# A change to a kernel

A Trainium2 kernel in raw Bass for eight cores. Each change is traced through the code before it is run; then its result is given, and at the end why.

## The inputs

From the reference program:

~~~python
kernel_name = 'mk_sandwich_d2_jaxref_r8_2bdd86'
~~~

The reference program's inputs, by name, type and shape, before any split over the cores:

~~~text
L0_attn_x: float32 [8, 512, 128]
L0_attn_Wq: float32 [128, 128]
L0_attn_gq: float32 [128]
L0_attn_bq: float32 [128]
L0_attn_Wk: float32 [128, 128]
L0_attn_gk: float32 [128]
L0_attn_bk: float32 [128]
L0_attn_Wv: float32 [128, 128]
L0_attn_gv: float32 [128]
L0_attn_bv: float32 [128]
L0_attn_Wp: float32 [128, 128]
L0_attn_bp: float32 [128]
L0_ffn_gate_w: float32 [16, 128]
L0_ffn_w1: float32 [16, 64, 128]
L0_ffn_w2: float32 [16, 128, 64]
L0_ffn_sfc1: float32 [256, 128]
L0_ffn_sfc2: float32 [256, 128]
L0_ffn_sfc3: float32 [128, 256]
L1_attn_W_Q: float32 [128, 128]
L1_attn_W_K: float32 [128, 128]
L1_attn_W_V: float32 [128, 128]
L1_attn_W_K_prime: float32 [128, 128]
L1_attn_W_O: float32 [128, 128]
L1_attn_alpha: float32 []
L1_ffn_wqkv: float32 [2, 128, 1536]
L1_ffn_q_scale: float32 [2, 64]
L1_ffn_k_scale: float32 [2, 64]
L1_ffn_wo: float32 [2, 512, 128]
L1_ffn_ln_g: float32 [2, 128]
L1_ffn_ln_b: float32 [2, 128]
L1_ffn_w1: float32 [2, 128, 682]
L1_ffn_b1: float32 [2, 682]
L1_ffn_w2: float32 [2, 341, 128]
L1_ffn_b2: float32 [2, 128]
~~~

## The kernel

This version passes the check below. Parts that the changes do not touch are left out, as marked.

~~~python
from contextlib import ExitStack
import numpy as np
import concourse.bass as bass
from concourse import mybir
ALU = mybir.AluOpType
ACT = mybir.ActivationFunctionType
AX = mybir.AxisListType
F32 = mybir.dt.float32
F32R = mybir.dt.float32r
BF16 = mybir.dt.bfloat16
U32 = mybir.dt.uint32
P = 128
B, N, D = 8, 512, 128
T = N // P
# ... lines 15 to 19 left out
NEG = -1e30
EXPERTS, HID_E, SHARED = 16, 64, 256
UNITS = SHARED // P + EXPERTS * HID_E // P
HEADS, HD = 16, 8
G = HEADS // 4
LAYERS, LH, LD = 2, 8, 64
INNER = LH * LD
PAIRS = LH // 2
BACK = 64
# ... lines 29 to 35 stand in the diff
            return ctx.enter_context(nc.sbuf_tensor(name, shape, dt))
        def signal(name):
            return ctx.enter_context(nc.semaphore(name))
        ps = ctx.enter_context(nc.psum_tensor("ps", [P, 8, 512], F32))
        arena = ctx.enter_context(nc.sbuf_tensor("arena", [P, 8192], F32))
        arena2 = ctx.enter_context(nc.sbuf_tensor("arena2", [P, TILES * (D + 1)], F32))
        def part(start, *dims, arena=arena):
            names = "abcdef"[:len(dims)]
            size = int(np.prod(dims))
            flat = arena[:, start:start + size]
            if len(dims) == 1:
                return flat
            return flat.rearrange(f"p ({' '.join(names)}) -> p {' '.join(names)}", **dict(zip(names, dims)))
        w0 = sb("w0", [P, 4, D])
        gb_sb = sb("gb_sb", [P, 6])
        bp_sb = sb("bp_sb", [P, D])
        gate_sb = sb("gate_sb", [P, EXPERTS])
# ... lines 53 to 61 stand in the diff
        wo_sb = sb("wo_sb", [P, LAYERS, PAIRS, D])
        lngb_sb = sb("lngb_sb", [P, LAYERS, 2])
        fw1_sb = sb("fw1_sb", [P, LAYERS, 2 * HID_F])
# ... lines 65 to 67 left out
        mats = sb("mats", [P, 4, P])
        ident, shift, carry, blocks = (mats[:, i, :] for i in range(4))
        ident_bf = sb("ident_bf", [P, P], BF16)
        sel_f = part(REST * D, 8, P)[0:3 * EXPERTS]
        sel = sb("sel", [3 * EXPERTS, 8, P], BF16)
        band_f = part(3 * 4 * N, 2, P)
        band = sb("band", [P, 2, P], BF16)
        small = sb("small", [P, 81])
        half_neg = small[:, 0:16]
        ident_r = sb("ident_r", [P, P], F32R)
        calm = sb("calm", [P, N], BF16)
# ... lines 79 to 85 stand in the diff
        xn_all = part(0, TILES, D + 1, arena=arena2)
        r_st = sb("r_st", [P, REST, 6])
# ... lines 88 to 91 left out
        wcov = part(0, 3, D)
# ... lines 93 to 95 left out
        sig = part(2048, 3, N, arena=arena2)
# ... lines 97 to 102 left out
        xT = sb("xT", [P, N])
# ... lines 104 to 122 left out
        disp_T = sb("disp_T", [3 * EXPERTS, N], BF16)
        act_h = sb("act_h", [P, 2, N])
# ... lines 125 to 134 stand in the diff
        oT = sb("oT", [P, N])
        rec = sb("rec", [P, T * 4])
        o_nrm = sb("o_nrm", [P, 2, T * 4, HD])
        att = o_rows
        sq = part(0, 2, INNER)
        ssq = sb("ssq", [P, 2, LH])
        rn = sb("rn", [P, T, 2, LH])
        ra = part(1024, LH, LD)
        rb = part(1536, LH, LD)
        qk_rows = part(2048, 2, INNER)
        v_rows = part(3072, T, D)
        qT = part(0, 2, PAIRS, P, arena=arena2)
        v_mix = part(1024, T, INNER, arena=arena2)
        rq = wa_sb[:, 0:2 * INNER // P, :].rearrange("p (i a) c -> p i (a c)", i=2)
        kT = sb("kT", [P, PAIRS, (T + 1) * P])
        v_loc = part(5120, T, INNER)
        rows_of = (y, o_rows, y)
        scratch = sb("scratch", [P, 1])
# ... lines 153 to 188 left out
        s_rows = signal("s_rows")
        s_turned = signal("s_turned")
# ... lines 191 to 212 left out
        s_hid = signal("s_hid")
        s_down = signal("s_down")
# ... lines 215 to 222 stand in the diff
        s_shift = signal("s_shift")
        s_sps = signal("s_sps")
        s_exp = signal("s_exp")
# ... lines 226 to 263 left out
        out_rows = out.rearrange("(t p) d -> p t d", p=P)
        FIRST_LOADS = [(mats[:], c_mat), (w0[:], wl0)]
# ... lines 266 to 274 stand in the diff
        FIRST_LOADED = 16 * len(FIRST_LOADS)
        LOADED = {use: 16 * len(loads) for use, loads in LOADS.items()}
        block = ctx.enter_context(nc.Block())
        STEPS = 2 * G
        STEP = 8
# ... lines 280 to 294 stand in the diff
        PROBS = 2
        WEIGH = TILE
# ... lines 297 to 302 left out
        H2 = N // 2
# ... lines 304 to 321 left out
        def tiles_before(k):
            return T * (k - 1) if k <= 2 else 2 * T + 2 * (k - 3)
# ... lines 324 to 326 left out
        def _(sp):
            def store_out():
                for h in range(2):
                    half = slice(2 * h, 2 * h + 2)
                    sp.wait_ge(s_final, h + 1)
                    sp.dma_start(out_rows[:, half, :], xc[:, half, :]).then_inc(s_out, 16)
            sp.dma_start(x_in[:, :, :], x[:, 0:T, :]).then_inc(p_own, 16)
            for c in range(CHUNKS):
                r = slice(c * CHUNK, (c + 1) * CHUNK)
                sp.dma_start(x_rest[:, r, :], x[:, T + c * CHUNK:T + (c + 1) * CHUNK, :]).then_inc(p_rest[c], 16)
# ... lines 337 to 342 stand in the diff
                    sp.dma_start(v_mix[0:64, t, :], v_loc[0:64, t, :]).then_inc(l_mix[t], 16)
                    if t + 1 < T:
                        sp.dma_start(v_mix[64:P, t + 1, :], v_loc[64:P, t, :]).then_inc(l_mix[t + 1], 16)
            store_out()
            sp.wait_ge(s_out, 32)
        @block.gpsimd
        def _(pool):
            pool.memset(calm[:, :], 0.0)
# ... lines 351 to 355 left out
            for c in range(CHUNKS):
# ... lines 357 to 360 left out
                pool.tensor_tensor(r_nm[:, r], r_mv[:, r, 0], r_rs[:, r], ALU.mult)
                pool.drain()
                pool.tensor_scalar(r_nm[:, r], r_nm[:, r], -1.0, None, ALU.mult).then_inc(p_rstd, 1)
# ... lines 364 to 368 left out
            pool.tensor_copy(sel[:, :, :], sel_f[:, :, :]).then_inc(c_moe, 1)
            for k in range(1, 3):
                pool.wait_ge(a_var, k)
                pool.tensor_tensor((ln_rs, ln_rs2)[k - 1][:, :], ln_ve[:, :], half_neg[:, 0:T], ALU.pow).then_inc(a_rstd, 1)
            pool.wait_ge(s_w["staged"], LOADED["staged"])
# ... lines 374 to 387 stand in the diff
                dst = ln_rs2 if k in (2, 4) else ln_rs
                pool.wait_ge(s_var, k)
                pool.tensor_tensor(dst[:, 0:m], ln_ve[:, 0:m], half_neg[:, 0:m], ALU.pow).then_inc(s_rstd, 1)
            pool.tensor_tensor(v_aug[:, :, :, :].rearrange("p t h c -> p (t h) c"),
                               one_at_hd.unsqueeze(1).to_broadcast([P, T * HEADS, 32]),
                               zero.unsqueeze(2).to_broadcast([P, T * HEADS, 32]), ALU.add).then_inc(s_vone, 1)
# ... lines 394 to 397 left out
            pool.tensor_copy(band[:, :, :], band_f[:, :, :])
            H = LD // 2
            for l in range(LAYERS):
                for i in range(2):
                    sc = qks_sb[:, l, i, :].unsqueeze(1).to_broadcast([P, T, LD])
                    pool.tensor_tensor(rot[:, l, 2 * i, :, :], rot_in[:, 2 * i, :, :], sc, ALU.mult)
# ... lines 404 to 415 left out
            def q_rows(l, t):
# ... lines 417 to 420 left out
                pool.tensor_tensor(qk_rows[:, 0, :], rq[:, 0, :], rq[:, 1, :], ALU.add).then_inc(l_qrow, 1)
# ... lines 422 to 445 left out
        def _(act):
            act.dma_start(small[:], c_small).then_inc(s_small, 16)
            for dst, src in FIRST_LOADS:
                act.dma_start(dst, src).then_inc(s_w0, 16)
# ... lines 450 to 452 left out
            act.copy(xT[:, :], ps[:, 0, :]).then_inc(p_cols, 1)
# ... lines 454 to 459 left out
            act.activation(cov[:, :], ps[:, 4, 0:D + 1], ACT.Copy, scale=1.0 / (B * N)).then_inc(p_cov, 1)
            act.wait_ge(p_h, 3)
            act.wait_ge(n_aff, 1)
            for i in (2, 0, 1):
                act.activation(sig[:, i, :], ps[:, 1 + i, :], ACT.Sigmoid,
                               bias=bn[:, 3, i:i + 1], scale=bn[:, 2, i:i + 1]).then_inc(s_sig, 1)
            act.wait_ge(a_turned, 1)
            act.copy(v_rows.rearrange("p t d -> p (t d)"), ps[:, 3, :]).then_inc(a_cols, 1)
            act.wait_ge(s_vvwps, 1)
            act.copy(vvw[:, :], ps[:, 4, P:2 * P]).then_inc(s_vvw, 1)
            def columns(k, dst):
                act.wait_ge(s_turned, k)
                act.copy(dst, ps[:, 0, :]).then_inc(s_cols, 1)
            act.wait_ge(a_turned, 2)
            act.copy(xT[:, :], ps[:, 0, :]).then_inc(a_cols, 1)
# ... lines 475 to 477 left out
            for n in range(UNITS):
                if n == 2:
                    act.wait_ge(s_dispps, 1)
                    act.copy(disp_T[:, :], ps[0:3 * EXPERTS, 5, :]).then_inc(s_dispT, 1)
                act.wait_ge(s_up, n + 1)
                if n >= 2:
# ... lines 484 to 495 stand in the diff
            def exps(e):
                w, jp = divmod(e, 2)
                if jp == 0 and w >= 3:
                    act.wait_ge(s_pv, 2 * (w - 2))
                for i in range(2):
                    m = 2 * e + i
# ... lines 502 to 509 stand in the diff
                .then_inc(s_vaug, 1)
            for k in range(BODIES):
                e, s, r = k - EXP_AFTER, k // STEP - 1, k % STEP
                if 0 <= e < EXPS:
# ... lines 514 to 521 stand in the diff
                        act.wait_ge(s_ops, s - 1)
                    act.copy(oT[:, :], ps[:, 6, :]).then_inc(s_oT, 1)
            columns(2, xT[:, :])
            act.wait_ge(s_zero, 1)
            act.wait_ge(s_w["local"], LOADED["local"])
            def columns_late(l, h):
                act.wait_ge(s_turned, turn_no(l, 0, h))
                act.copy(hT[0:64, H2 * h:H2 * h + H2], ps[0:64, sum_bank[h], H2:N])
                w = H2 - h
                act.copy(hT[64:P, H2 * h + 1:H2 * h + 1 + w], ps[64:P, sum_bank[h], H2:H2 + w])\
                    .then_inc(s_cols, 1)
            def normed_columns(l, h):
                act.wait_ge(s_turned, turn_no(l, 1, h))
                act.activation(xT[:, H2 * h:H2 * h + H2], ps[:, sum_bank[h], 0:H2], ACT.Identity,
                               bias=lngb_sb[:, l, 1:2], scale=lngb_sb[:, l, 0:1]).then_inc(s_cols, 1)
            def gelu(l, h, c):
# ... lines 538 to 541 left out
                act.activation(act_h[0:m, i % 2, 0:H2], ps[0:m, up_bank[h] + c % 2, 0:H2], ACT.Gelu,
                               bias=fb1_sb[0:m, l, 1, c:c + 1]).then_inc(f_act, 1)
# ... lines 544 to 550 left out
            def values(l, t):
                i = l * T + t + 1
                act.wait_ge(l_qkv, 3 * i)
                act.copy(v_loc[:, t, :], ps[:, 2, :]).then_inc(l_v, 1)
# ... lines 555 to 559 left out
            def turned_q(l, t):
                act.wait_ge(l_qps, l * T + t + 1)
                act.copy(qT[:, t % 2, :, :].rearrange("p a n -> p (a n)"), ps[:, 6, :]).then_inc(l_qT, 1)
            def turned_probs(l, t, e):
# ... lines 564 to 566 left out
                act.copy(l_pT[:, e, :, :].rearrange("p a n -> p (a n)"), ps[:, 5 + e, :]).then_inc(l_pT_in, 1)
            def exps(l, t, e):
# ... lines 569 to 571 left out
                for a in range(PAIRS):
                    h = 2 * a + e
                    last = act.activation(l_p[:, h, :], ps[:, 3 + e, a * P:(a + 1) * P], ACT.Exp,
                                          bias=l_nb[:, h:h + 1], scale=l_sc[:, t % 2, h:h + 1])
                last.then_inc(l_exp, 1)
            def heads_out(l, t):
                act.wait_ge(l_pv, l * T + t + 1)
                act.copy(l_oT[:, :, :].rearrange("p a n -> p (a n)"), ps[:, 7, :]).then_inc(l_o, 1)
# ... lines 580 to 620 left out
        def _(dve):
            H = LD // 2
            def moments(src, var):
# ... lines 624 to 629 left out
                dve.tensor_scalar(ln_ve[:, :], ln_mv[:, :, 1], EPS, None, ALU.add).then_inc(var, 1)
            def normed(src, dst, rows=None):
                for t in range(T):
                    tile = dve.tensor_scalar(dst[:, t, :], src[:, t, :], ln_mv[:, t, 0:1], ln_rs2[:, t:t + 1],
                                             ALU.subtract, ALU.mult)
                    if rows:
                        tile.then_inc(rows, 1)
                dve.drain()
            def residual_norm(k, src, x_old, shifted, x_new, dst, var, rstd, rows):
# ... lines 639 to 650 left out
                dve.tensor_tensor(ln_ve[:, :], ln_ve[:, :], x_vk[:, :], ALU.add).then_inc(var, 1)
# ... lines 652 to 669 left out
            def rest_stats(c):
# ... lines 671 to 678 left out
                dve.tensor_scalar(r_ve[:, r], r_mv[:, r, 1], EPS, None, ALU.add).then_inc(p_var, 1)
            dve.wait_ge(p_rstd, 1)
            for t in range(T):
                dve.tensor_scalar(xn_all[:, t, 0:D], x_in[:, t, :], ln_mv[:, t, 0:1], ln_rs[:, t:t + 1],
                                  ALU.subtract, ALU.mult).then_inc(p_rows, 1)
# ... lines 684 to 686 left out
            for t in range((CHUNKS - 1) * CHUNK, REST):
                dve.tensor_scalar(xn_all[:, T + t, 0:D], x_rest[:, t, :], r_rs[:, t:t + 1], r_nm[:, t:t + 1],
                                  ALU.mult, ALU.add).then_inc(p_last, 1)
# ... lines 690 to 692 left out
            dve.tensor_tensor(wcov[:, :, :], ps[:, 5, 0:3 * D].rearrange("p (i d) -> p i d", i=3), w0[:, 0:3, :],
                              ALU.mult).then_inc(p_prod, 1)
# ... lines 695 to 701 left out
            dve.tensor_scalar(bn[:, 0, :], bn[:, 0, :], 0.0, EPS, ALU.max, ALU.add).then_inc(n_var, 1)
# ... lines 703 to 707 left out
            dve.tensor_tensor(bn[:, 3, :], bn[:, 4, :], bn[:, 0, :], ALU.subtract).then_inc(n_aff, 1)
            dve.wait_ge(s_vvps, 1)
            dve.tensor_tensor(vv[:, :], ps[:, 4, 0:P], blocks, ALU.mult).then_inc(s_vv, 1)
            dve.wait_ge(s_sig, 3)
            dve.tensor_tensor(sig[:, 0, :], sig[:, 0, :], sig[:, 1, :], ALU.mult).then_inc(s_qk, 1)
# ... lines 713 to 717 left out
            def rows_ready(tiles):
                dve.drain().then_inc(s_rows, tiles)
# ... lines 720 to 725 left out
            dve.tensor_tensor(top_d[:, :], top_v[:, :, 1], top_v[:, :, 0], ALU.subtract).then_inc(s_top, 1)
# ... lines 727 to 737 left out
            for i in range(2):
                dve.tensor_tensor(disp[:, 2 + i, :, :], disp[:, i, :, :],
                                  top_w[:, i, :].unsqueeze(2).to_broadcast([P, T, EXPERTS]), ALU.mult)
            dve.drain()
            dve.tensor_tensor(disp[:, 0, :, :], disp[:, 2, :, :], disp[:, 3, :, :], ALU.add)
# ... lines 743 to 746 left out
            dve.tensor_tensor(disp[:, 1, :, :], disp[:, 0, :, :], disp_p[:, :, 0:E], ALU.subtract)
# ... lines 748 to 750 left out
            dve.tensor_tensor(disp_p[:, :, 2 * E:3 * E], disp[:, 1, :, :], disp_p[:, :, E:2 * E], ALU.subtract)\
                .then_inc(s_disp, 1)
            for n in range(UNITS):
                dve.wait_ge(s_silu, n + 1)
                if n >= 2:
                    dve.wait_ge(s_down, n - 1)
                dve.tensor_tensor(hid[:, n % 2, :], ps[:, 3 + n % 2, :], act_h[:, n % 2, :], ALU.mult)\
# ... lines 758 to 779 stand in the diff
                g, a = divmod(s, 2)
                dve.wait_ge(s_ops, s + 1)
                o = ps[:, 7, :].rearrange("p (u c) -> p u c", c=32)
                dve.reciprocal(rec[:, :], o[:, :, HD])
                dve.drain()
                dve.scalar_tensor_tensor(o_nrm[:, a, :, :], o[:, :, 0:HD], alpha_sb[:, a:a + 1],
                                         rec[:, :].unsqueeze(2).to_broadcast([P, T * 4, HD]), ALU.mult, ALU.mult)\
                    .then_inc(s_onrm, 1)
                dve.drain()
                if a == 1:
# ... lines 790 to 804 stand in the diff
            dve.wait_ge(s_lout, 1)
            residual_norm(3, ps[:, 1, :].rearrange("p (t d) -> p t d", t=T), xb, o_rows, xc, y, s_var, s_rstd, s_rows)
            def half_moments(l, h):
# ... lines 808 to 815 left out
                dve.tensor_scalar(ln_ve[:, 0:2], ln_mv[:, 0:2, 1], EPS, None, ALU.add).then_inc(s_var, 1)
            def half_normed(l, h):
                dve.wait_ge(s_rstd, half_norm_no(l, h))
                for i in range(2):
                    for dst, src in ((xn[:, 2 * h + i, 0:64], rows_of[l][:, 2 * h + i, 0:64]),
# ... lines 821 to 823 left out
                    last.then_inc(s_rows, 1)
                dve.drain()
            def hidden(l, h, c):
# ... lines 827 to 830 left out
                dve.scalar_tensor_tensor(hid[0:m, i % 2, 0:H2], ps[0:m, up_bank[h] + c % 2, H2:N],
                                         fb1_sb[0:m, l, 0, c:c + 1], act_h[0:m, i % 2, 0:H2],
                                         ALU.add, ALU.mult).then_inc(f_hid, 1)
            def ff_rows(l, h):
                src, dst = (v[:, 2 * h:2 * h + 2, :] for v in (rows_of[l], rows_of[l + 1]))
# ... lines 836 to 851 left out
            def rotated(l, t, c):
# ... lines 853 to 857 left out
                src = ps[:, c, :].rearrange("p (h d) -> p h d", d=LD)
# ... lines 859 to 866 left out
                else:
                    dve.drain()
                    dve.tensor_tensor(ra[:, :, :], ra[:, :, :], rb[:, :, :], ALU.add).then_inc(l_kread, 1)
# ... lines 870 to 880 left out
            def local_max(l, t, e):
# ... lines 882 to 886 left out
                dve.tensor_tensor(l_nb[:, r], l_mx[:, r], l_sc[:, t % 2, r], ALU.mult).then_inc(l_max, 1)
# ... lines 888 to 893 left out
            def last_moments(h):
# ... lines 895 to 900 left out
                dve.tensor_scalar(ln_ve[:, 0:2], ln_mv[:, 0:2, 1], EPS, None, ALU.add).then_inc(s_var, 1)
            def last_added(h):
# ... lines 903 to 908 left out
                dve.tensor_tensor(xc[:, half, :], xc[:, half, :], xn[:, half, :], ALU.add).then_inc(s_final, 1)
# ... lines 910 to 915 left out
            for l, n in timetable():
# ... lines 917 to 940 left out
                if n in HALF_START:
                    dve.drain()
                    half_moments(l, HALF_START.index(n))
                if n - 1 in HALF_START:
                    half_normed(l, HALF_START.index(n - 1))
# ... lines 946 to 953 left out
                if l == LAYERS - 1:
                    if n in HALF_DONE:
                        last_moments(HALF_DONE.index(n))
                    if n - 1 in HALF_DONE:
# ... lines 958 to 965 stand in the diff
                return last
            def stir(bank, times):
                for _ in range(times):
                    pe.matmul(ps[:, bank, :], calm[:, 0:P], calm[:, :], start=True, stop=True)
# ... lines 970 to 975 left out
            turn(xn_all[:, :, 0:D], ps[:, 0, :], p_rows).then_inc(p_turned, 1)
# ... lines 977 to 979 left out
            for i in range(3):
                pe.matmul(ps[:, 1 + i, :], w0[:, i, :], xT[:, :], start=True, stop=True).then_inc(p_h, 1)
# ... lines 982 to 1004 left out
            stir(0, 3)
# ... lines 1006 to 1009 left out
            stir(0, 1)
            pe.wait_ge(s_vv, 1)
            pe.matmul(ps[:, 4, P:2 * P], vv[:, :], w0[:, 3, :], start=True, stop=True).then_inc(s_vvwps, 1)
            stir(0, 1)
            pe.wait_ge(s_vvw, 1)
            pe.wait_ge(s_qk, 1)
            for t in range(T):
                last = pe.matmul(ps[:, 3, t * P:(t + 1) * P], sig[:, 0, t * P:(t + 1) * P], vvw[:, :],
# ... lines 1018 to 1024 stand in the diff
            pe.wait_ge(a_var, 2)
            stir(0, 5)
            turn(xn, ps[:, 0, :], a_rows).then_inc(a_turned, 1)
            stir(7, 2)
# ... lines 1029 to 1031 left out
            for t in range(T):
                last = pe.matmul(ps[:, 6, t * EXPERTS:(t + 1) * EXPERTS], xT[:, t * P:(t + 1) * P], gate_sb[:, :],
                                 start=True, stop=True)
            last.then_inc(s_logit, 1)
            def down(n):
                pe.wait_ge(s_hid, n + 1)
                for t in range(T):
                    last = pe.matmul(ps[:, 7, t * P:(t + 1) * P], hid[:, n % 2, t * P:(t + 1) * P], wd_sb[:, n, :],
                                     start=(n == 0 and t == 0), stop=(n == UNITS - 1), skip_group_check=True)
                last.then_inc(s_down, 1)
            for n in range(UNITS):
# ... lines 1043 to 1050 left out
                pe.matmul(ps[:, 1 + n % 2, :], wa_sb[:, n, :], xT[:, :], start=True, stop=True)
                if n < 2:
                    last = pe.matmul(ps[:, 3 + n % 2, :], wu_sb[:, n, :], xT[:, :], start=True, stop=True)
                else:
                    if n == 2:
                        pe.wait_ge(s_dispT, 1)
                    last = pe.matmul(ps[:, 3 + n % 2, :], sel[:, n - 2, :], disp_T[:, :], start=True, stop=True)
# ... lines 1058 to 1061 left out
            stir(0, 8)
            pe.wait_ge(s_var, 1)
            stir(0, 10)
# ... lines 1065 to 1092 stand in the diff
                                     start=False, stop=True, skip_group_check=True)
                last.then_inc(s_mps, 1)
            def scores_for_exps(m):
                w, j = divmod(m, 4)
                s, kt = divmod(w, 4)
# ... lines 1098 to 1100 left out
                if 3 <= m < ALL_FIVE + 3:
                    pe.wait_ge(s_exp, m - 2)
# ... lines 1103 to 1109 stand in the diff
                half = slice(h * (N // 2), (h + 1) * (N // 2))
                pe.wait_ge(s_exp, 4 * w + 4)
                if kt == 0 and h == 0 and s >= 1:
                    pe.wait_ge(s_oT, s)
                for j in range(4):
                    last = pe.matmul(ps[32 * j:32 * j + 32, 6, half], v_aug[:, kt, 4 * (s // 2) + j, :],
                                     prob[:, w % 3, j, half], start=(kt == 0 and h == 0), stop=(kt == T - 1),
                                     skip_group_check=True)
                last.then_inc(s_pv, 1)
            def turn_output(s):
                pe.wait_ge(s_oT, s + 1)
# ... lines 1121 to 1133 stand in the diff
                for i in range(2):
                    if k < EXPS:
# ... lines 1136 to 1141 stand in the diff
                    stir(5, 2)
                if 3 <= e < EXPS + 3:
                    weigh((e - 3) // 2, (e - 3) % 2)
                if r == 0 and 0 <= s < STEPS:
# ... lines 1146 to 1155 stand in the diff
                    free = (s_onrm, s)
            stir(2, 8)
            turn_rows(2, att)
# ... lines 1159 to 1165 stand in the diff
            pe.wait_ge(s_var, 3)
            stir(2, 10)
            pe.wait_ge(s_var, 4)
            stir(2, 5)
            def turn_half(l, what, h):
                k = turn_no(l, what, h)
                src = (rows_of[l], xn)[what]
                for i in range(2):
                    pe.wait_ge(s_rows, tiles_before(k) + i + 1)
                    o = H2 * (1 - what) + P * i
                    last = pe.transpose(ps[:, sum_bank[h], o:o + P], src[:, 2 * h + i, :], ident)
                last.then_inc(s_turned, 1)
# ... lines 1178 to 1183 left out
            def turn_q_or_k(l, t, c):
                i = l * T + t + 1
                rows, turned = ((l_qrow, l_qps), (l_krow, l_kps))[c]
                pe.wait_ge(rows, i)
# ... lines 1188 to 1216 left out
            def local_weigh(l, t):
# ... lines 1218 to 1221 left out
                for a in range(PAIRS):
                    for w in range(2):
                        for e in range(2):
                            h, q = 2 * a + e, slice(64 * w, 64 * w + 64)
                            last = pe.matmul(ps[64 * e:64 * e + 64, 7, a * P + 64 * w:a * P + 64 * w + 64],
                                             (v_mix, v_loc)[w][:, t, h * LD:(h + 1) * LD], l_pT[:, e, a, q],
                                             start=(a == 0 and w == 0), stop=(a == PAIRS - 1 and w == 1),
                                             skip_group_check=True)
# ... lines 1230 to 1262 left out
            def ff_down(l, h, c):
                i, m = chunk_no(l, h, c), FF[c][1]
                pe.wait_ge(f_hid, i + 1)
                for t in range(2):
                    last = pe.matmul(ps[:, sum_bank[h], t * P:(t + 1) * P], hid[0:m, i % 2, t * P:(t + 1) * P],
                                     fw2_sb[0:m, l, c, :], start=(c == 0 and t == 0), stop=(c == 2),
                                     skip_group_check=True)
# ... lines 1270 to 1326 left out
def rotary_tables():
    half = np.arange(0, LD, 2, dtype=np.float32)
    inv_freq = (np.float32(1.0) / np.float32(10000.0) ** (half / np.float32(LD))).astype(np.float32)
    t = np.arange(N, dtype=np.float32)
    freqs = (t[:, None] * inv_freq[None, :]).astype(np.float32)
    freqs = np.concatenate([freqs, freqs], axis=-1)
    base = (half + np.float32(0.4 * LD)) / np.float32(1.4 * LD)
    power = (t - N // 2) / np.float32(32.0)
    scale = base[None, :] ** power[:, None]
    scale = np.concatenate([scale, scale], axis=-1)
    sign = np.where(np.arange(LD) < LD // 2, -1.0, 1.0).astype(np.float32)
    cos, sin = np.cos(freqs), np.sin(freqs) * sign
    tables = np.stack([cos * scale, sin * scale, cos / scale, sin / scale])
    return tables.astype(np.float32).reshape(4, T, P, LD).transpose(2, 0, 1, 3)
def constants():
    mats = np.zeros((P, 4, P), np.float32)
    mats[:, 0] = np.eye(P)
    mats[:, 1] = np.eye(P, k=1)
    mats[P - 1, 2, 0] = 1.0
    mats[:, 3] = np.kron(np.eye(HEADS), np.ones((HD, HD))) * HD ** -0.5
    sel = np.zeros((3 * EXPERTS, 8, P), np.float32)
    for e in range(EXPERTS):
        sel[e::EXPERTS, e // 2, HID_E * (e % 2):HID_E * (e % 2) + HID_E] = 1.0
    q, c = np.arange(BACK)[:, None], np.arange(BACK)[None, :]
    own, back = c <= q, c >= q
    later = np.concatenate([back, own], axis=1)
    seen = np.stack([np.concatenate([np.concatenate([own, back & some], axis=1), later], axis=0)
                     for some in (True, False)], axis=1)
    band = np.where(seen, 0.0, NEG)
    small = np.zeros((P, 81), np.float32)
    small[:, 48 + HD] = 1.0
# ... lines 1358 to 1368 stand in the diff
    i = {k: np.asarray(v) for k, v in inputs.items()}
    L0, F0, L1, F1 = "L0_attn_", "L0_ffn_", "L1_attn_", "L1_ffn_"
    def cat(parts, axis=1):
        return np.concatenate(parts, axis=axis)
    def rows(v, shape):
        return np.broadcast_to(v, shape)
    fb1 = np.zeros((LAYERS, 2, 3 * P), np.float32)
    fb1[:, :, 0:HID_F] = i[F1 + "b1"].reshape(LAYERS, 2, HID_F)
    fw2 = np.zeros((LAYERS, 3 * P, D), np.float32)
    fw2[:, 0:HID_F] = i[F1 + "w2"]
    arrays = {
        "wl0": np.stack([i[L0 + w].T for w in ("Wq", "Wk", "Wv", "Wp")], axis=1),
        "gb": np.stack([i[L0 + w] for w in ("gq", "bq", "gk", "bk", "gv", "bv")], axis=1),
        "bp": rows(i[L0 + "bp"], (P, D)),
# ... lines 1383 to 1387 left out
        "wl1": np.stack([i[L1 + w].T for w in ("W_Q", "W_K", "W_K_prime", "W_V", "W_O")], axis=1),
        "alpha": rows(i[L1 + "alpha"].reshape(1, 1), (P, 1)),
        "wqkv": i[F1 + "wqkv"].reshape(LAYERS, D, 3, INNER).transpose(1, 0, 2, 3),
        "qks": rows(np.stack([i[F1 + "q_scale"], i[F1 + "k_scale"]], axis=1)[None], (P, LAYERS, 2, LD)),
        "wo": i[F1 + "wo"].reshape(LAYERS, PAIRS, P, D).transpose(2, 0, 1, 3),
        "lngb": np.stack([i[F1 + "ln_g"], i[F1 + "ln_b"]], axis=1).transpose(2, 0, 1),
        "fw1": i[F1 + "w1"].transpose(1, 0, 2),
        "fb1": fb1.reshape(LAYERS, 2, 3, P).transpose(3, 0, 1, 2),
# ... lines 1396 to 1402 stand in the diff
    cores = []
    for c in range(B):
# ... lines 1405 to 1407 left out
    args = [nc.dram_tensor(k, a.shape, mybir.dt.from_np(a.dtype), kind="ExternalInput").ap()
            for k, a in cores[0].items()]
    args.append(nc.dram_tensor("out", (N, D), F32, kind="ExternalOutput").ap())
# ... lines 1411 to 1413 left out
~~~

## The check

Each version is built for the chip and then run in the instruction-level simulator with its race detector on. The run must end, and the outputs must be finite and agree with the reference within bounds. A version can fail by a data race, a semaphore race, a deadlock, NaN or inf, wrong values, a read of memory that it has not written, or a refusal by the build. The simulator fills memory that was never written with NaN and refuses most reads of bytes that still belong to an earlier tile. The race detector takes semaphore waits and drains, with what follows from them, as order. Queue order serves between TensorE's matmuls and transposes, except in the row-tile case below; on another engine it does not order a compute instruction's write after an earlier compute instruction's read, whatever the distance. It also counts as data races, when nothing orders them, two engines on one PSUM bank and 32-partition quadrant, reads included; two matmuls from different row tiles of one tiling mode into one bank and quadrant; and two Pool instructions in which different Q7 cores both read or both write the same 16 partitions, the cores being counted from each operand's start partition. A wait on an engine's compute instruction covers its earlier compute instructions. Most reads of SBUF or PSUM bytes last written under another tensor's name are refused, padding included.

## Change 1, to the kernel above

~~~diff
--- before.py
+++ after.py
@@ -29,7 +29,7 @@
 HID_F = 341
 FF = [(0, 128), (128, 128), (256, HID_F - 256)]
 def build(nc, x, wl0, gb, bp, gate, ew_a, ew_u, ew_d, wl1, alpha, wqkv, qks, wo, lngb, fw1, fb1, fw2, fb2,
-          c_mat, c_sel, c_band, c_small, c_rot, out):
+          c_mat, c_sel, c_band, c_small, c_rot, c_place, out):
     ctx = ExitStack()
     with ctx:
         def sb(name, shape, dt=F32):
@@ -53,9 +53,9 @@
         wa_sb = sb("wa_sb", [P, UNITS, P])
         wu_sb = sb("wu_sb", [P, 2, P])
         wd_sb = sb("wd_sb", [P, UNITS, D])
-        w1_in = part(3 * 4 * N + 1408, 3, D)
-        w1_sb = sb("w1_sb", [P, 2, D])
-        waug = sb("waug", [P, 3, G, 4, 4, HD])
+        w1_sb = sb("w1_sb", [P, 5, D])
+        place_in = part(3 * 4 * N + 1408, 4, P)
+        place = sb("place", [P, 4, P], F32R)
         alpha_sb = sb("alpha_sb", [P, 2])
         wqkv_sb = sb("wqkv_sb", [P, LAYERS, 3, INNER])
         qks_sb = sb("qks_sb", [P, LAYERS, 2, LD])
@@ -79,7 +79,7 @@
         iota = small[:, 16:32]
         one_at_hd, zero = small[:, 48:80], small[:, 80:81]
         one = small[:, 17:18]
-        q_low, k_low, kp_low, k_one, kp_one = (small[:, 32 + i:33 + i] for i in range(5))
+        k_ones = small[:, 32:34]
         rot_in = part(3 * 4 * N + 384, 4, T, LD)
         rot = sb("rot", [P, LAYERS, 4, T, LD])
         x_rest = part(0, REST, D)
@@ -125,10 +125,11 @@
         hid = sb("hid", [P, 2, N])
         cov = hid[:, 1, 0:D + 1]
         vv, vvw = hid[:, 0, 0:D], hid[:, 0, D:2 * D]
-        rnd = sb("rnd", [P, 2, N], F32R)
-        q_max = sb("q_max", [P, 2, N], F32R)
+        near = sb("near", [P, 3, N], F32R)
+        left = sb("left", [P, 3, N], F32R)
+        q_max = sb("q_max", [P, G, N], F32R)
         q_exp = sb("q_exp", [P, 2, N], F32R)
-        kk = sb("kk", [P, 2, 2, N], F32R)
+        kk = sb("kk", [P, G, 2, N], F32R)
         v_aug = sb("v_aug", [P, T, HEADS, 32])
         mx = sb("mx", [P, 2, T, P], F32R)
         prob = part(0, 3, 4, N)
@@ -215,8 +216,12 @@
         s_vps = signal("s_vps")
         s_vaug = signal("s_vaug")
         s_proj = signal("s_proj")
-        s_rnd = signal("s_rnd")
-        s_part = signal("s_part")
+        s_ones = signal("s_ones")
+        s_near = signal("s_near")
+        s_placed = signal("s_placed")
+        s_first = signal("s_first")
+        s_left = signal("s_left")
+        s_spread = [[signal(f"s_spread{g}{kind}") for kind in range(3)] for g in range(G)]
         s_aps = signal("s_aps")
         s_amax = signal("s_amax")
         s_mps = signal("s_mps")
@@ -266,9 +271,9 @@
         LOADS = {
             "norm": [(gb_sb[:], gb), (bp_sb[:], bp)],
             "moe": [(gate_sb[:], gate), (sel_f, c_sel), (wa_sb[:], ew_a), (wu_sb[:], ew_u), (wd_sb[:], ew_d)],
-            "staged": [(band_f, c_band), (rot_in, c_rot), (qks_sb[:], qks), (w1_in, wl1[:, 0:3, :]),
+            "staged": [(band_f, c_band), (rot_in, c_rot), (qks_sb[:], qks), (place_in, c_place),
                        (alpha_sb[:, 0:1], alpha)],
-            "heads": [(w1_sb[:], wl1[:, 3:5, :])],
+            "heads": [(w1_sb[:], wl1)],
             "local": [(wqkv_sb[:], wqkv), (wo_sb[:], wo),
                       (lngb_sb[:], lngb), (fw1_sb[:], fw1), (fb1_sb[:], fb1), (fw2_sb[:], fw2), (fb2_sb[:], fb2)],
         }
@@ -280,15 +285,13 @@
         EXP_AFTER = STEP + 2
         EXPS = STEP * STEPS
         BODIES = EXPS + EXP_AFTER + 6
-        PROJECT_IN = {2: 2}
-        for g in range(1, G):
-            PROJECT_IN |= {16 * g - 12: 3 * g, 16 * g - 5: 3 * g + 1, 16 * g + 2: 3 * g + 2}
         ALL_FIVE = -(-2 * (EXPS - EXP_AFTER) // 3) * 3
         def exp_bank(m):
             return m % 3 if m < ALL_FIVE else (m - ALL_FIVE) % 5
         KINDS = (1, 0, 2)
-        def proj_bank(i):
-            return i if i < 2 else 7
+        TERMS = ((0, 0, 1), (0, 1, 0), (0, 1, 0))
+        KIND_BANK = (0, 1, 1)
+        SPREAD = 16 * 3
         TILE = 4
         PROJECT = -2 * TILE
         TURN = PROJECT + 5
@@ -337,6 +340,19 @@
             for use, loads in LOADS.items():
                 for dst, src in loads:
                     sp.dma_start(dst, src).then_inc(s_w[use], 16)
+            def spread(g, kind):
+                dst = q_max[:, g, :] if kind == 0 else kk[:, g, kind - 1, :]
+                for r in range(3):
+                    src = (near, left)[TERMS[kind][r]]
+                    sp.dma_start(dst[r:P:4, :].bitcast(F32), src[32 * g:32 * g + 32, kind, :].bitcast(F32))\
+                        .then_inc(s_spread[g][kind], 16)
+            sp.wait_ge(s_ones, 1)
+            sp.wait_ge(s_near, 3)
+            sp.wait_ge(s_left, 3)
+            spread(0, 2)
+            for g in range(1, G):
+                for kind in KINDS:
+                    spread(g, kind)
             for l in range(LAYERS):
                 for t in range(T):
                     sp.wait_ge(l_v, l * T + t + 1)
@@ -374,14 +390,14 @@
             pool.wait_ge(s_disp, 1)
             pool.memset(mx[:, :, :, :].bitcast(F32), 0.0)
             pool.tensor_copy(ident_r[:, :], ident)
-            pool.memset(waug[:, :, :, :, :, :], 0.0)
+            pool.tensor_copy(place[:, :, :], place_in[:, :, :])
+            pool.memset(q_max[:, :, :].bitcast(F32), 0.0)
+            for a in range(2):
+                pool.tensor_copy(kk[:, :, a, :], k_ones[:, a:a + 1].unsqueeze(2).to_broadcast([P, G, N]))
             pool.drain()
             pool.memset(hT[64:P, 0:1], 0.0)
             pool.drain().then_inc(s_zero, 1)
-            for i in range(3):
-                for r in range(3):
-                    pool.tensor_copy(waug[:, i, :, :, r, :],
-                                     w1_in[:, i, :].rearrange("p (g j d) -> p g j d", g=G, d=HD))
+            pool.drain().then_inc(s_ones, 1)
             pool.tensor_scalar(alpha_sb[:, 1:2], alpha_sb[:, 0:1], -1.0, 1.0, ALU.mult, ALU.add)
             pool.drain().then_inc(c_heads, 1)
             def rstd(k, m=T):
@@ -484,12 +500,9 @@
                     act.wait_ge(s_hid, n - 1)
                 act.activation(act_h[:, n % 2, :], ps[:, 1 + n % 2, :], ACT.Silu).then_inc(s_silu, 1)
             columns(1, xT[:, :])
-            def rounded(i):
-                act.wait_ge(s_proj, i + 1)
-                if i >= 2:
-                    act.wait_ge(s_part, i - 1)
-                act.activation(rnd[:, i % 2, :], ps[:, proj_bank(i), :], ACT.Identity,
-                               bias=(0.0, k_one, kp_one)[KINDS[i % 3]]).then_inc(s_rnd, 1)
+            def rounded(kind):
+                act.wait_ge(s_proj, KINDS.index(kind) + 1)
+                act.copy(near[:, kind, :], ps[:, KIND_BANK[kind], :]).then_inc(s_near, 1)
             def shifts(s):
                 act.wait_ge(s_mps, s + 1)
                 act.copy(q_exp[:, s % 2, :], ps[:, 7, :]).then_inc(s_shift, 1)
@@ -502,8 +515,17 @@
                     act.wait_ge(s_sps, m + 1)
                     act.activation(prob[:, w % 3, 2 * jp + i, :], ps[:, exp_bank(m), :], ACT.Exp,
                                    scale=HD ** -0.5).then_inc(s_exp, 1)
-            for i in range(2):
-                rounded(i)
+            def placed(i):
+                act.wait_ge(s_placed, i + 1)
+                dst = (kk[:, 0, 0, :], q_max[:, 0, :])[i]
+                act.activation(dst, ps[:, (2, 6)[i], :], ACT.Identity, bias=(k_ones[:, 0:1], 0.0)[i]).then_inc(s_first, 1)
+            rounded(KINDS[0])
+            rounded(KINDS[1])
+            act.wait_ge(s_ones, 1)
+            placed(0)
+            placed(1)
+            rounded(KINDS[2])
+            act.activation(scratch[:, :], zero, ACT.Exp)
             act.wait_ge(s_vone, 1)
             act.wait_ge(s_vps, 1)
             act.copy(v_aug[:, :, :, 0:HD], ps[:, 7, :].rearrange("p (t h d) -> p t h d", t=T, d=HD))\
@@ -514,8 +536,6 @@
                     exps(e)
                 if r == 0 and 0 <= s < STEPS:
                     shifts(s)
-                if k in PROJECT_IN:
-                    rounded(PROJECT_IN[k])
                 if r == 4 and s >= 1:
                     act.wait_ge(s_pv, 8 * s)
                     if s >= 2:
@@ -758,22 +778,16 @@
                     .then_inc(s_hid, 1)
             dve.wait_ge(s_down, UNITS)
             residual_norm(1, ps[:, 7, :].rearrange("p (t d) -> p t d", t=T), xa, o_rows, xb, xn, s_var, s_rstd, s_rows)
-            def parts(i):
-                g, kind = i // 3, KINDS[i % 3]
-                dve.wait_ge(s_rnd, i + 1)
-                if kind == 0 and g >= 2:
-                    dve.wait_ge(s_mps, 2 * (g - 1))
-                if kind and g >= 2:
-                    dve.wait_ge(s_exp, 2 * STEP * (2 * (g - 2) + kind))
-                dst = q_max[:, g % 2, :] if kind == 0 else kk[:, g % 2, kind - 1, :]
-                dve.scalar_tensor_tensor(dst, rnd[:, i % 2, :], (q_low, k_low, kp_low)[kind],
-                                         ps[:, proj_bank(i), :], ALU.mult, ALU.add).then_inc(s_part, 1)
+            def remainder(kind):
+                dve.wait_ge(s_near, KINDS.index(kind) + 1)
+                dve.tensor_tensor(left[:, kind, :], ps[:, KIND_BANK[kind], :], near[:, kind, :].bitcast(F32), ALU.subtract)\
+                    .then_inc(s_left, 1)
             def maxima(n):
                 s, qt, j = n // 16, n // 4 % 4, n % 4
                 if s >= 2 and n % 16 == 0:
                     dve.wait_ge(s_mps, s - 1)
                 dve.wait_ge(s_aps, n + 1)
-                c = 32 * j + 24 + s % 2
+                c = 32 * j + 3 + 4 * (s % 2)
                 dve.tensor_reduce(mx[:, s % 2, qt, c:c + 1], ps[:, 3 + n % 3, :], AX.X, ALU.max,
                                   negate=True).then_inc(s_amax, 1)
             def output(s):
@@ -790,15 +804,15 @@
                     first, second = (o_nrm[:, i, :, :].rearrange("p (t j) d -> p t (j d)", t=T) for i in range(2))
                     dve.tensor_tensor(att[:, :, 32 * g:32 * g + 32], first, second, ALU.add)
             dve.wait_ge(c_heads, 1)
-            for i in range(2):
-                parts(i)
+            remainder(KINDS[0])
+            remainder(KINDS[1])
             for k in range(BODIES):
                 s, r = k // STEP - 1, k % STEP
+                if k == 1:
+                    remainder(KINDS[2])
                 if k < EXPS:
                     maxima(2 * k)
                     maxima(2 * k + 1)
-                if k - 1 in PROJECT_IN:
-                    parts(PROJECT_IN[k - 1])
                 if r == 7 and s >= 1:
                     output(s - 1)
             rows_ready(T)
@@ -958,8 +972,10 @@
                         last_added(HALF_DONE.index(n - 1))
         @block.tensor
         def _(pe):
-            def turn(src, dst, rows=None, count=0):
+            def turn(src, dst, rows=None, count=0, idle=None):
                 for t in range(T):
+                    if idle is not None:
+                        stir(idle, 1)
                     if rows:
                         pe.wait_ge(rows, count + (t + 1))
                     last = pe.transpose(dst[:, t * P:(t + 1) * P], src[:, t, :], ident)
@@ -1018,7 +1034,7 @@
                                  start=True, stop=True)
             last.then_inc(s_oput, 1)
             def turn_rows(k, src):
-                turn(src, ps[:, 0, :], s_rows, tiles_before(k)).then_inc(s_turned, 1)
+                turn(src, ps[:, 0, :], s_rows, tiles_before(k), idle=5).then_inc(s_turned, 1)
             stir(0, 10)
             pe.wait_ge(a_var, 1)
             stir(0, 10)
@@ -1065,28 +1081,31 @@
             pe.wait_ge(s_var, 2)
             stir(0, 5)
             turn_rows(1, xn)
-            stir(5, 2)
+            stir(5, 3)
             pe.wait_ge(s_cols, 1)
             pe.wait_ge(c_heads, 1)
             pe.wait_ge(s_w["heads"], LOADED["heads"])
-            def project_heads(i):
-                g, kind = i // 3, KINDS[i % 3]
-                pe.matmul(ps[:, proj_bank(i), :], waug[:, kind, g, :, :, :].rearrange("p j r d -> p (j r d)"),
-                          xT[:, :], start=True, stop=True).then_inc(s_proj, 1)
+            def project_heads(kind):
+                pe.matmul(ps[:, KIND_BANK[kind], :], w1_sb[:, kind, :], xT[:, :], start=True, stop=True).then_inc(s_proj, 1)
             def scores_for_maxima(n):
                 s, qt, j = n // 16, n // 4 % 4, n % 4
                 g, a = divmod(s, 2)
                 r = slice(32 * j, 32 * j + 32)
                 if n % 16 == 0:
-                    pe.wait_ge(s_part, 3 * g + 2 + a)
+                    if g == 0:
+                        pe.wait_ge(s_first, 2)
+                    else:
+                        pe.wait_ge(s_spread[g][0], SPREAD)
+                    if g or a:
+                        pe.wait_ge(s_spread[g][1 + a], SPREAD)
                 if n >= 3:
                     pe.wait_ge(s_amax, n - 2)
-                pe.matmul(ps[:, 3 + n % 3, :], q_max[r, g % 2, qt * P:(qt + 1) * P], kk[r, g % 2, a, :],
+                pe.matmul(ps[:, 3 + n % 3, :], q_max[r, g, qt * P:(qt + 1) * P], kk[r, g, a, :],
                           start=True, stop=True).then_inc(s_aps, 1)
             def turn_maxima(s):
                 g, a = divmod(s, 2)
                 stir(7, 2)
-                pe.matmul(ps[:, 7, :], ident_r[:, :], q_max[:, g % 2, :], start=True, stop=False, skip_group_check=True)
+                pe.matmul(ps[:, 7, :], ident_r[:, :], q_max[:, g, :], start=True, stop=False, skip_group_check=True)
                 pe.wait_ge(s_amax, 16 * (s + 1))
                 for qt in range(T):
                     last = pe.matmul(ps[:, 7, qt * P:(qt + 1) * P], mx[:, a, qt, :], ident_r[:, :],
@@ -1103,7 +1122,7 @@
                 elif m >= ALL_FIVE + 5:
                     pe.wait_ge(s_exp, m - 4)
                 r = slice(32 * j, 32 * j + 32)
-                pe.matmul(ps[:, exp_bank(m), :], kk[r, g % 2, a, kt * P:(kt + 1) * P], q_exp[r, a, :],
+                pe.matmul(ps[:, exp_bank(m), :], kk[r, g, a, kt * P:(kt + 1) * P], q_exp[r, a, :],
                           start=True, stop=True).then_inc(s_sps, 1)
             def weigh(w, h):
                 s, kt = divmod(w, 4)
@@ -1121,13 +1140,25 @@
                 for t in range(T):
                     last = pe.transpose(ps[:, 7, t * P:(t + 1) * P], oT[:, t * P:(t + 1) * P], ident)
                 last.then_inc(s_ops, 1)
-            for i in range(2):
-                project_heads(i)
-            for t in range(T):
-                last = pe.matmul(ps[:, 7, t * P:(t + 1) * P], xT[:, t * P:(t + 1) * P], w1_sb[:, 0, :],
-                                 start=True, stop=True)
-            last.then_inc(s_vps, 1)
+            def project_values():
+                for t in range(T):
+                    last = pe.matmul(ps[:, 7, t * P:(t + 1) * P], xT[:, t * P:(t + 1) * P], w1_sb[:, 3, :],
+                                     start=True, stop=True)
+                last.then_inc(s_vps, 1)
+            def place_first(i):
+                kind, bank = KINDS[i], (2, 6)[i]
+                pe.wait_ge(s_near, i + 1)
+                pe.matmul(ps[:, bank, :], place[:, 2 * i, :], near[:, kind, :], start=True, stop=False)
+                pe.wait_ge(s_left, i + 1)
+                pe.matmul(ps[:, bank, :], place[:, 2 * i + 1, :], left[:, kind, :], start=False, stop=True)\
+                    .then_inc(s_placed, 1)
+            project_heads(KINDS[0])
+            project_heads(KINDS[1])
+            stir(6, 1)
+            place_first(0)
             stir(6, 2)
+            place_first(1)
+            stir(7, 3)
             free = (s_vaug, 1)
             for k in range(BODIES):
                 e, s, r = k - EXP_AFTER, k // STEP - 1, k % STEP
@@ -1136,6 +1167,10 @@
                         scores_for_maxima(2 * k + i)
                     if 0 <= e < EXPS:
                         scores_for_exps(2 * e + i)
+                if k == 0:
+                    project_heads(KINDS[2])
+                if k == 1:
+                    project_values()
                 if e < 3:
                     stir(6, 3)
                 if k > EXPS and e < EXPS:
@@ -1146,10 +1181,6 @@
                     pe.wait_ge(*free)
                     turn_maxima(s)
                     free = (s_shift, s + 1)
-                if k in PROJECT_IN:
-                    pe.wait_ge(*free)
-                    project_heads(PROJECT_IN[k])
-                    free = (s_part, PROJECT_IN[k] + 1)
                 if r == 7 and s >= 1:
                     pe.wait_ge(*free)
                     turn_output(s - 1)
@@ -1159,7 +1190,7 @@
             stir(2, 2)
             pe.wait_ge(s_cols, 2)
             for t in range(T):
-                last = pe.matmul(ps[:, 1, t * P:(t + 1) * P], xT[:, t * P:(t + 1) * P], w1_sb[:, 1, :],
+                last = pe.matmul(ps[:, 1, t * P:(t + 1) * P], xT[:, t * P:(t + 1) * P], w1_sb[:, 4, :],
                                  start=True, stop=True)
             last.then_inc(s_lout, 1)
             stir(2, 6)
@@ -1358,11 +1389,15 @@
     small[:, 0:16] = -0.5
     small[:, 16:32] = np.arange(16)
     r = np.arange(P) % 32
-    small[:, 32] = np.where((r >= 16) & (r < 24), -1.0, 0.0)
     for i in range(2):
-        small[:, 33 + i] = np.where((r >= 8) & (r < 16), -1.0, 0.0) + (r == 24 + i)
-        small[:, 35 + i] = r == 24 + i
-    return [mats, sel, band.astype(np.float32), small, rotary_tables()]
+        small[:, 32 + i] = r == 3 + 4 * i
+    place = np.zeros((P, 4, P), np.float32)
+    for j in range(4):
+        for d in range(HD):
+            for i, terms in enumerate(((0, 1, 0), (0, 0, 1))):
+                for r in range(3):
+                    place[HD * j + d, 2 * i + terms[r], 32 * j + 4 * d + r] = 1.0
+    return [mats, sel, band.astype(np.float32), small, rotary_tables(), place]
 def kernel(**inputs):
     import concourse.bacc as bacc
     from concourse.bass_utils import run_bass_kernel_spmd
@@ -1396,7 +1431,7 @@
         "fw2": fw2.reshape(LAYERS, 3, P, D).transpose(2, 0, 1, 3),
         "fb2": rows(i[F1 + "b2"][None], (P, LAYERS, D)),
     }
-    for name, a in zip(("c_mat", "c_sel", "c_band", "c_small", "c_rot"), constants()):
+    for name, a in zip(("c_mat", "c_sel", "c_band", "c_small", "c_rot", "c_place"), constants()):
         arrays[name] = a
     arrays = {k: np.ascontiguousarray(a) for k, a in arrays.items()}
     tiles = i[L0 + "x"].reshape(B, T, P, D)
~~~

### Trace

1. The diff, hunk by hunk.
 - `build` gains `c_place`.
 - `w1_in` and `waug` go, `w1_sb` grows to `[P, 5, D]`, and `place_in` (arena 7552) and `place` are added.
 - `k_ones = small[:, 32:34]` replaces five columns.
 - `near` and `left` `[P, 3, N]` replace `rnd`. `q_max` and `kk` get a slot per group.
 - `s_rnd` and `s_part` go. `s_ones`, `s_near`, `s_placed`, `s_first`, `s_left` and `s_spread` come.
 - "staged" loads `place_in`; "heads" loads all of `wl1`.
 - `PROJECT_IN` and `proj_bank` go. `TERMS`, `KIND_BANK = (0, 1, 1)` and `SPREAD = 48` come.
 - SP gains `spread`. Pool initialises `place`, `q_max` and `kk`.
 - ACT gets `rounded(kind)` and `placed`. DVE gets `remainder`, and the maxima column moves.
 - PE gets `idle` stirs in bank 5, `place_first` (banks 2 and 6), `project_values` (bank 7 at k=1) and new waits.
 - `w1_sb[:, 4, :]` is used late; constants and names follow.

2. Row layout. Does the DMA layout match the matmul layout? `dst[r:P:4, :]` for r = 0, 1, 2 gives 32 rows 4m+r from source rows 32g+m. With m = 8j+d that is 32j+4d+r. The constant sets `place[HD * j + d, 2 * i + terms[r], 32 * j + 4 * d + r]`, the same row for g = 0. Its tuples are (0,1,0) for i=0 (kind 1) and (0,0,1) for i=1 (kind 0), equal to `TERMS[1]` and `TERMS[0]`. The products are near·near + near·left + left·near. Closed.

3. Row of the maximum. Rows with remainder 3 modulo 4 receive no DMA and no placed value. `small[:, 32 + i] = r == 3 + 4 * i` puts 1 in row 3 of `kk[.., 0, :]` and row 7 of `kk[.., 1, :]`. The column `32 * j + 3 + 4 * (s % 2)` matches. For g=0, a=0 the bias `k_ones[:, 0:1]` restores the one; elsewhere Pool's copy put it there. `q_max` holds zero there, so the first scores are unshifted. The two `mx` slots each use one column per head. Closed.

4. Pool initialisation. `place_in` is 7552..8064, inside 8192, just past `rot_in` (6528..7552). Pool has waited for "staged" before reading it. `kk` copies and the `q_max` memset start at partition 0, so the cores agree. `hT[64:P, 0:1]` starts at 64, but has a drain on each side. `k_ones[:, a:a+1].unsqueeze(2)` is [P,1,1], broadcast to [P,4,512]. `s_ones` is raised by a drain after all of it. PE reads `place` after `c_heads`, raised by a later drain. Closed.

5. Start of the head stage, traced for deadlock. PE projects kind 1 into bank 1 (s_proj 1) and kind 0 into bank 0 (s_proj 2). ACT's `rounded(1)` and `rounded(0)` wait 1 and 2. DVE's `remainder` waits s_near 1 and 2. `place_first(0)` waits s_near 1 and s_left 1, and `place_first(1)` 2 and 2. ACT's `placed` waits s_placed 1 and 2, giving s_first 2. PE's n=0 waits s_first 2, does n=0 and 1, then projects kind 2 (s_proj 3). ACT's third `rounded` waits 3. DVE does maxima 0 and 1, then `remainder(2)` on s_near 3. PE at k=1 has n=3 waiting s_amax 1, already reachable, then `project_values` raises s_vps for ACT. No cycle.

6. PSUM banks here. Is bank 1 rewritten by kind 2 while read? Both readers of kind 1 finished, because `place_first(0)` waited s_near 1 and s_left 1. ACT reads bank 0 while DVE reads bank 1, which are separate. Each DVE remainder follows ACT's copy of the same bank by s_near. `stir(6, 2)` precedes `place_first(1)`, and the later `stir(6, 3)` follows the s_first 2 wait, so ACT's read of bank 6 is over. `stir(7, 3)` comes before `project_values` on one queue. Bank 7 is next reused at k=8 behind `free = (s_vaug, 1)`. Closed.

7. First exps scores, k=10, banks 0 to 2. Bank 2's reader `placed(0)` is covered by s_first. Bank 1's last readers are ACT's third copy and `remainder(2)`. The latter precedes maxima(2), and PE by then has waited a larger s_amax; a wait covers earlier DVE work, and DVE itself waited s_near 3. Closed.

8. Spread. SP waits s_ones 1, s_near 3, s_left 3, so all of `near` and `left` is written. Three DMAs of 16 reach exactly 48 on a dedicated semaphore; the full count means all landed, as the Trainium skill's DMA page states. At n=16 (g=0, a=1) PE waits `s_spread[0][2]`, which `spread(0, 2)` raises. At n=32 it waits `[1][0]` and `[1][1]`; at n=48 `[1][0]` and `[1][2]`; at n=112 `[3][0]` and `[3][2]`. `[0][0]` and `[0][1]` are never waited on. SP needs nothing from later PE work, so no deadlock. The destinations are in slots nobody else writes after s_ones. Closed.

9. Removed waits. The old waits on s_mps and s_exp guarded reuse of two `q_max` and `kk` slots. With G = 4 slots written once each there is no reuse. The `free` chain loses only the projection links; bank 7 then passes s_vaug, s_shift and s_onrm in turn. Closed.

10. Idle stirs. `turn_rows(1, xn)` stirs bank 5, last read by ACT's `disp_T` copy, which PE waited for through s_dispT. `turn_rows(2, att)` comes after the bank 5 maxima, all waited for by `turn_maxima(7)` at s_amax 128. The transposes are in bank 0. Closed.

11. Operand legality. Could the DMA be refused? Both sides are bitcast to F32, so there is no cast, and the Trainium skill's DMA page allows casts only from GpSimd. Partitions step in dim 0 only. Bytes come from rounded F32R tensors, so values are sound; whether the build objects to F32R matmul data produced by an F32 write is not settled here, though `mx` is memset through the same bitcast. DVE's subtraction has one PSUM input. Matmul operands `place` and `near` are both F32R.

12. Weights and space. `w1_sb` indices 0..4 are Q, K, K', V, O; kinds 0..2, values 3 and output 4 agree. Growth per partition is 12 + 4 + 8 + 2 + 1.5 KiB less 4 + 6, so 17.5 KiB. The total cannot be formed, since many allocations are left out; this remains a risk.

13. The scratch `Exp` reads `zero`, loaded with `small`; nothing printed reads its result. The argument order `c_rot, c_place, out` follows the dictionary order.

14. Weighing. No race, cycle or wrong index was found. The riskiest access is PE's read of DMA-spread `q_max` and `kk`, closed by `pe.wait_ge(s_spread[g][0], SPREAD)` and its partner. What remains is space and a builder objection to the bitcast DMA. The forecast is a pass.

Verdict before the run: it passes the check (chance of passing: 77 in 100).

### Result

The version passed the check. It also gave the right result on a Trainium2 chip.

## Why change 1 passed

A near version deadlocked:

~~~text
DeadlockException: Deadlock detected!
simulate(): machine quiescent with 36 timeline(s) still parked — deadlock:
  core 0 I-1353: parked on SemWait { wait: SyncWait { sync_type: semaphore, id: 180, ant_name: Some("s_aps"), wait_mode: sem_ge_imm, wait_value: Some(17), wait_reg: None }, receive_overhead_ns: 7 }
  core 0 I-215: parked on SemWait { wait: SyncWait { sync_type: semaphore, id: 132, ant_name: Some("s_var"), wait_mode: sem_ge_imm, wait_value: Some(3), wait_reg: None }, receive_overhead_ns: 35 }
[cut]
~~~

From that version to this one:

~~~diff
--- before.py
+++ after.py
@@ -341,10 +341,4 @@
                 for dst, src in loads:
                     sp.dma_start(dst, src).then_inc(s_w[use], 16)
-            for l in range(LAYERS):
-                for t in range(T):
-                    sp.wait_ge(l_v, l * T + t + 1)
-                    sp.dma_start(v_mix[0:64, t, :], v_loc[0:64, t, :]).then_inc(l_mix[t], 16)
-                    if t + 1 < T:
-                        sp.dma_start(v_mix[64:P, t + 1, :], v_loc[64:P, t, :]).then_inc(l_mix[t + 1], 16)
             def spread(g, kind):
                 dst = q_max[:, g, :] if kind == 0 else kk[:, g, kind - 1, :]
@@ -360,4 +354,10 @@
                 for kind in KINDS:
                     spread(g, kind)
+            for l in range(LAYERS):
+                for t in range(T):
+                    sp.wait_ge(l_v, l * T + t + 1)
+                    sp.dma_start(v_mix[0:64, t, :], v_loc[0:64, t, :]).then_inc(l_mix[t], 16)
+                    if t + 1 < T:
+                        sp.dma_start(v_mix[64:P, t + 1, :], v_loc[64:P, t, :]).then_inc(l_mix[t + 1], 16)
             store_out()
             sp.wait_ge(s_out, 32)
~~~

The change adds work to SP, whose waits hold everything coded after them; the Trainium skill's DMA page says that a DMA's semaphore wait happens on the issuing sequencer before dispatch. PE cannot pass the second head set until `spread(0, 2)` has landed: at n=16 (g=0, a=1) it meets `pe.wait_ge(s_spread[g][1 + a], SPREAD)`.

Here SP calls `spread` before the loop containing `sp.wait_ge(l_v, l * T + t + 1)`. Its own waits, `s_ones`, `s_near` 3 and `s_left` 3, need only Pool's initialisation and the third projection, which PE issues at k=0, before n=16. So the DMAs go out.

The near version put the `l_v` loop first. `l_v` is raised by ACT's `values`, in the local stage after all head work. That work waits for PE, PE for `s_spread[0][2]`, and SP for `l_v`: a cycle.

The message fits. Scores 0 to 15 raise `s_aps` to 16, and `maxima(16)` waits for 17, the parked value. The wait on `s_var` 3 is likely Pool's `rstd` for the norm after the heads. The SP and PE waits are not among the printed lines, so those links come from the code.

The trace in hindsight. The forecast was right. Step 8 decided it: SP's three waits need only early work, and the `n=16` wait on `[0][2]` is fed by `spread(0, 2)`. It says that SP "needs nothing from later PE work" but never names the `l_v` loop or its place after the spread, which is the line order that the near version breaks.

Recounted: 3 × 16 = 48; n=112 gives g=3, a=1; growth 27.5 − 10 = 17.5 KiB. The result settles the doubts of steps 11 and 12: the build accepts the bitcast DMA into F32R tensors and the space fits. Step 12 rested on left-out allocations, and step 10's claim about bank 5's last earlier reader partly on left-out lines.

To carry over. When DMAs feeding an earlier stage are added to a queue that also carries a later stage's waits, list every wait coded before them on that queue and check that none needs work which itself waits for those DMAs.
